# A change to a kernel

A Trainium2 kernel in raw Bass. Each change is traced through the code before it is run; then its result is given, and at the end why.

## The inputs

From the reference program:

~~~python
kernel_name = 'mk_vit_tower_d1_tok_img4096_r4_0de3b4'
~~~

The reference program's inputs, by name, type and shape:

~~~text
x: float32 [64, 128, 64, 2]
L0_tok_log_dt: float32 [128]
L0_tok_B: float32 [128, 64, 2]
L0_tok_inv_A_real: float32 [128, 64]
L0_tok_A_imag: float32 [128, 64]
L0_attn_wq: float32 [1024, 1024]
L0_attn_wk: float32 [256, 1024]
L0_attn_wv: float32 [256, 1024]
L0_attn_wo: float32 [1024, 1024]
L0_ffn_W_base: float32 [1024, 1024]
L0_ffn_b_base: float32 [1024]
L0_ffn_lora_A: float32 [16, 8, 1024]
L0_ffn_lora_B: float32 [16, 1024, 8]
L0_ffn_router_W: float32 [16, 1024]
L0_ffn_router_b: float32 [16]
L0_ffn_domain_prior: float32 [16]
L0_ffn_active: int32 [4]
~~~

## The kernel

This version passes the check below. Parts that the changes do not touch are left out, as marked.

~~~python
import math
from contextlib import ExitStack
import concourse.bass as bass
import numpy as np
from concourse import mybir
P = 128
ALU = mybir.AluOpType
ACT = mybir.ActivationFunctionType
AX_X = mybir.AxisListType.X
F32 = mybir.dt.float32
F16 = mybir.dt.float16
I32 = mybir.dt.int32
# ... lines 13 to 24 stand in the diff
TURN = 6.2831850
XS = 512.0
LSHIFT = 2.0 ** -20
# ... lines 28 to 30 left out
C_ID, C_Q, C_L0, C_MASK, C_COS, C_SIN, C_E, C_LAST = 0, 128, 129, 385, 513, 545, 577, 578 + 0
# ... lines 32 to 34 left out
def constants():
# ... lines 36 to 43 left out
    c[:, C_COS:C_COS + HD] = np.concatenate([cos, cos], 1).astype(np.float32) * LSHIFT
    c[:, C_SIN:C_SIN + HD] = np.concatenate([-sin, sin], 1).astype(np.float32) * LSHIFT
    c[0:NE, C_E] = np.arange(NE)
# ... lines 47 to 53 stand in the diff
        def pb(name, shape, dt=F32):
            return ctx.enter_context(nc.psum_tensor(name, shape, dt))
        ldt = sb("ldt", [P, 1])
        iar = sb("iar", [P, NS])
        aim = sb("aim", [P, NS])
        bri = sb("bri", [P, NS, 2])
        dt = sb("dt", [P, 1])
        ear = sb("ear", [P, NS])
# ... lines 62 to 68 stand in the diff
        wre = sb("wre", [P, L1 - 1, NS])
        wim = sb("wim", [P, L1 - 1, NS])
        tmp = sb("tmp", [P, 18, NS])
        gre = sb("gre", [P, L1, NS])
        gim = sb("gim", [P, L1, NS])
        mix = sb("mix", [P, 6, L1 - 1, NS])
        NT = 2 * L1 + 2
        tab_h = sb("tab_h", [P, NT, P])
        tab = sb("tab", [P, NT, P])
        tabc = sb("tabc", [P, 2, NT, CH])
        xc = sb("xc", [P, 2, CH // 2, NS, 2])
        xr = sb("xr", [P, 2, CH // 2, 2, NS])
        xs = sb("xs", [P, 2, CH // 2, 2, NS])
        u = sb("u", [P, 2, CH, L0])
# ... lines 83 to 92 stand in the diff
        s_xin = [sem(f"x_loaded{i}") for i in range(2)]
        s_kst = [sem(f"k_stored{i}") for i in range(2)]
        s_at = sem("act_table_step")
# ... lines 96 to 100 left out
        s_tabc = sem("chunk_tables")
        s_xs = sem("x_split")
        s_ct = sem("c_turned")
        s_u = sem("turns_ready")
        s_k = sem("whole_turns")
        s_f = sem("fraction_ready")
# ... lines 107 to 123 stand in the diff
            sp.dma_start(const[:, :], ident).then_inc(s_tabin, 16)
            sp.dma_start(ldt[:, :], log_dt.rearrange("(h a) -> h a", a=1)).then_inc(s_tabin, 16)
# ... lines 126 to 171 stand in the diff
            def step(ins):
                n[0] += 1
                ins.then_inc(s_at, 1)
# ... lines 175 to 180 left out
            for m in range(1, L1):
                step(nc.scalar.activation(wmag[:, m - 1], re[:, :], ACT.Exp, scale=float(m * L0)))
            act.wait_ge(s_dt, 11)
            step(nc.scalar.activation(sines[:, :, :], turns[:, :, :], ACT.Sin, scale=TURN))
            act.wait_ge(s_tt, 2)
# ... lines 186 to 244 stand in the diff
            def step(ins):
                n[0] += 1
                ins.then_inc(s_dt, 1)
                dve.wait_ge(s_dt, n[0])
            V = nc.vector
            TS, TT, STT = V.tensor_scalar, V.tensor_tensor, V.scalar_tensor_tensor
# ... lines 251 to 259 left out
            TS(whole[:, :, :], turns[:, :, :], ROUND, -ROUND, ALU.add, ALU.add).then_inc(s_whole, 1)
# ... lines 261 to 302 left out
            step(TS(tab_h[:, L1:2 * L1, 0:NS], gim[:, :], -1.0, None, ALU.mult))
            step(TS(tab_h[:, L1:2 * L1, NS:P], gim[:, :], -1.0, None, ALU.mult))
            step(V.tensor_copy(tab_h[:, NT - 2, 0:NS], re[:, :]))
# ... lines 306 to 403 stand in the diff
        def sb(name, shape, dt=F32):
            return ctx.enter_context(nc.sbuf_tensor(name, shape, dt))
# ... lines 406 to 414 stand in the diff
        acti = sb("acti", [P, NA], I32)
        actf = sb("actf", [P, NA])
        hot = sb("hot", [NE, NA])
        own = sb("own", [P, NA])
        sel = sb("sel", [P, 4, NA, R])
# ... lines 420 to 438 stand in the diff
        s_wlo = sem("weights_low")
        s_ps = sem("small_product")
        s_lbt = sem("lora_b_turned")
        s_cst = sem("constants_made")
        jobs = []
# ... lines 444 to 446 left out
        for i in range(NO):
            for a in range(2):
                jobs.append((raw_b, i, a, "o"))
        for i in range(NO):
# ... lines 451 to 468 stand in the diff
            sp.dma_start(prb[:, 0:1], w["prior"].rearrange("(e o) -> e o", o=1)).then_inc(s_small, 16)
            sp.dma_start(prb[:, 1:2], w["router_b"].rearrange("(e o) -> e o", o=1)).then_inc(s_small, 16)
# ... lines 471 to 511 stand in the diff
                ins.then_inc(s_sc, 1)
                dve.wait_ge(s_sc, n[0])
            def hot_step(ins):
# ... lines 515 to 522 stand in the diff
                scale_step(TS(p.bitcast(I32), m.bitcast(I32), 0x7F800000, None, ALU.bitwise_and))
# ... lines 524 to 529 stand in the diff
            hot_step(TS(own[:, :], actf[:, :], const[:, C_OWN:C_OWN + 1], None, ALU.is_equal))
            for i in range(4):
                hot_step(TT(sel[:, i], own[:, :].unsqueeze(2).to_broadcast([P, NA, R]),
                            const[:, C_DR:C_DR + R].unsqueeze(1).to_broadcast([P, NA, R]), ALU.mult))
# ... lines 534 to 588 stand in the diff
            ins.then_inc(s_ps, 1)
            for c in range(KC):
                nc.tensor.matmul(ps_ar[:, c, 0:NA * R], la[:, c * P:(c + 1) * P],
# ... lines 592 to 614 stand in the diff
            return ctx.enter_context(nc.sbuf_tensor(name, shape, dt))
        def pb(name, shape, dt=F32):
            return ctx.enter_context(nc.psum_tensor(name, shape, dt))
        const, id16, scal, mpow, shift = (keep[k] for k in ("const", "id16", "scal", "mpow", "shift"))
# ... lines 619 to 701 left out
        s_z = sem("z_scaled")
# ... lines 703 to 707 left out
        s_v = sem("v_taken")
# ... lines 709 to 725 left out
        def await_(eng, s, n):
            if some(n):
                eng.wait_ge(s, n)
        block = ctx.enter_context(nc.Block())
        @block.sync
        def _(sp):
            def turn(b, attention, qkv, norm, rest, finish):
                if norm:
                    await_(sp, s_xn, b + 2)
                    sp.dma_start(hin[:, :], tok_h[bass.ds(b + 2, 1)].rearrange("o t k -> (o t) k")).then_inc(s_hin, 16)
                if finish:
                    sp.wait_ge(s_lev, (b - 1) * 2)
                    sp.dma_start(out[bass.ds(b - 2, 1)].rearrange("o t k -> (o t) k"), r[:, :]).then_inc(s_out, 16)
                if attention:
                    await_(sp, s_wev, b * 2)
                    sp.dma_start(hres[:, :], tok_h[bass.ds(b, 1)].rearrange("o t k -> (o t) k")).then_inc(s_hres, 16)
            turns(sp, turn)
            sp.wait_ge(s_out, CB * 16)
        @block.gpsimd
        def _(pool):
            def turn(b, attention, qkv, norm, rest, finish):
# ... lines 747 to 752 left out
                def rope(j):
                    n, a, hs = b + 1, j % 2, 8 if j == 0 else 16
                    pool.wait_ge(s_rope, n * 3 + (j + 1))
                    nc.gpsimd.tensor_tensor(rope_a[:, a, 0:hs], rope_a[:, a, 0:hs], rope_b[:, a, 0:hs],
                                            ALU.add).then_inc(s_rope2, 1)
# ... lines 758 to 762 left out
                if attention:
                    pool.wait_ge(s_vev, b + 1)
                    await_(pool, s_pv, b * 2)
                    nc.gpsimd.tensor_tensor(v_cur[:, :], v_next[:, :], shift[:, :].to_broadcast([P, HKV * HD]),
                                            ALU.mult).then_inc(s_v, 1)
# ... lines 768 to 786 left out
                if rest:
                    pool.wait_ge(s_yn, b)
                    nc.gpsimd.tensor_tensor(r[:, :], r[:, :], keep["bias"][:, :], ALU.add).then_inc(s_bias, 1)
# ... lines 790 to 793 left out
        def _(act):
            A = nc.scalar.activation
            def turn(b, attention, qkv, norm, rest, finish):
                n, m, p = b + 1, b + 2, b - 1
                def exps(u):
# ... lines 799 to 802 left out
                    for g in range(GR):
                        ins = A(probs[:, u % 2, g], masked[:, u % 2, g], ACT.Exp, bias=negmax[:, u % 2, g:g + 1],
                                scale=-1.0, accum_out=sums[:, u % 2, g:g + 1])
                    ins.then_inc(s_exp, 1)
                def copy_turned(c, u):
# ... lines 808 to 810 left out
                    A(probs_t[:, u % 4], turned[:, :, :].rearrange("p g t -> p (g t)"), ACT.Copy).then_inc(s_tev, 1)
# ... lines 812 to 815 left out
                def heads_high(c):
# ... lines 817 to 820 left out
                    if c == "k":
                        src = rope_a[:, 0, 0:8].unsqueeze(2).to_broadcast([P, 8, 2, HD])
                        dst = heads[:, 4].rearrange("p h (s w d) -> p h s w d", s=2, w=2)[:, :, :, 0]
                    else:
                        src = rope_a[:, job % 2, c % 2 * 8:c % 2 * 8 + 8].unsqueeze(2).to_broadcast([P, 8, 2, HD])
# ... lines 826 to 834 left out
                def high(dst, bank, i, ready, count, free, used, done):
                    act.wait_ge(ready, count + (i + 1))
                    await_(act, free, used)
                    A(dst[:, 4 * i:4 * i + 4], bank[:, :].rearrange("p (c t) -> p c t", c=4), ACT.Copy).then_inc(done, 1)
# ... lines 839 to 906 left out
        def _(dve):
            V = nc.vector
            TS, TT, STT = V.tensor_scalar, V.tensor_tensor, V.scalar_tensor_tensor
            def col(i):
                return scal[:, i:i + 1]
            def turn(b, attention, qkv, norm, rest, finish):
# ... lines 913 to 971 left out
                def low(dst, hi, bank, i, s_hi, count, done):
                    dve.wait_ge(s_hi, count + (i + 1))
                    TT(dst[:, 4 * i:4 * i + 4], bank[:, :].rearrange("p (c t) -> p c t", c=4), hi[:, 4 * i:4 * i + 4],
                       ALU.subtract).then_inc(done, 1)
# ... lines 976 to 1053 left out
                if rest:
# ... lines 1055 to 1057 left out
                    V.tensor_reduce(lmax[:, :], logit[:, :], AX_X, ALU.max, negate=True).then_inc(s_lmax, 1)
                if attention:
                    invert(6)
                if rest:
                    dve.wait_ge(s_lexp, b)
                    V.reciprocal(lrec[:, :], lsum[:, :]).then_inc(s_zd, 1)
                    dve.wait_ge(s_zd, p * 4 + 2)
                    TS(alpha[:, :], lexp[:, :], lrec[:, 0:1], LSHIFT, ALU.mult, ALU.mult).then_inc(s_zd, 1)
                    dve.wait_ge(s_zd, p * 4 + 3)
                    TT(za[:, :].rearrange("p (a r) -> p a r", r=R), bank_b[0][:, 0:NA * R].rearrange("p (a r) -> p a r", r=R),
                       alpha[:, :].unsqueeze(2).to_broadcast([P, NA, R]), ALU.mult).then_inc(s_z, 1)
                    dve.wait_ge(s_z, b)
                    await_(dve, s_zt, p)
                    zb = za[:, :].unsqueeze(1).to_broadcast([P, 2, NA * R])
                    V.tensor_copy(zs[:, 0], zb).then_inc(s_zd, 1)
                    dve.wait_ge(s_zd, p * 4 + 4)
                    TT(zs[:, 1], zb, zs[:, 0], ALU.subtract).then_inc(s_zs, 1)
# ... lines 1075 to 1087 left out
        def _(pe):
            MM = nc.tensor.matmul
            idt = const[:, C_ID:C_ID + P]
            def turn(b, attention, qkv, norm, rest, finish):
# ... lines 1092 to 1108 left out
                def attend(c, a):
                    pe.wait_ge(s_tev, c * 8 + (4 * a + 4))
                    pe.wait_ge(s_v, c + 1)
# ... lines 1112 to 1132 left out
                at = tuple((lambda t: lambda c: t[:, c // 4, c % 4])(t) for t in (at_hi, at_lo))
# ... lines 1134 to 1147 left out
                def wo(j, part):
# ... lines 1149 to 1166 left out
                def ffn(j, part):
                    dense(bank_b[1 - j][:, :], yt, "b", slice(j * 512, (j + 1) * 512), part, s_ff)
# ... lines 1169 to 1174 left out
                if finish:
                    pe.wait_ge(s_z, f + 1)
# ... lines 1177 to 1251 left out
                if attention:
                    turn_probs(b, 5)
                if qkv:
# ... lines 1255 to 1264 stand in the diff
                    turn_norm(xn, bank_a[0], 1, s_xt)
                if attention:
                    turn_probs(b, 6)
# ... lines 1268 to 1275 left out
def vit_tower_kernel(nc, x, log_dt, b_re_im, inv_a, a_imag, wq, wk, wv, wo, wb, b_base, lora_a, lora_b,
                     router_w, router_b, prior, active, const_in, out):
    tok_h = nc.dram_tensor("tok_h", [CB, T, D], F32).ap()
    with ExitStack() as ctx:
        def sem(name):
            return ctx.enter_context(nc.semaphore(name))
# ... lines 1282 to 1297 stand in the diff
        'L0_ffn_router_b', 'L0_ffn_domain_prior', 'L0_ffn_active']
def kernel(**inputs):
    import numpy as _np
# ... lines 1301 to 1315 left out
~~~

## The check

Each version is built for the chip and then run in the instruction-level simulator with its race detector on. The run must end, and the outputs must be finite and agree with the reference within bounds. A version can fail by a data race, a semaphore race, a deadlock, NaN or inf, wrong values, a read of memory that it has not written, or a refusal by the build. The simulator fills memory that was never written with NaN and refuses most reads of bytes that still belong to an earlier tile. The race detector takes semaphore waits and drains, with what follows from them, as order. Queue order serves between TensorE's matmuls and transposes, except in the row-tile case below; on another engine it does not order a compute instruction's write after an earlier compute instruction's read, whatever the distance. It also counts as data races, when nothing orders them, two engines on one PSUM bank and 32-partition quadrant, reads included; two matmuls from different row tiles of one tiling mode into one bank and quadrant; and two Pool instructions in which different Q7 cores both read or both write the same 16 partitions, the cores being counted from each operand's start partition. A wait on an engine's compute instruction covers its earlier compute instructions. Most reads of SBUF or PSUM bytes last written under another tensor's name are refused, padding included.

## Change 1, to the kernel above

~~~diff
--- before.py
+++ after.py
@@ -13,12 +13,13 @@
 CB, T, NS, D = 64, 128, 64, 1024
 L0 = 256
 L1 = D // L0
-CH = 16
+CH = 8
 NCH = T // CH
 HQ, HKV, HD = 32, 8, 32
 GR = HQ // HKV
 KC = D // P
 NQKV = (HQ + 2 * HKV) * HD
+NQ, NO = NQKV // P, D // P
 NE, NA, R = 16, 4, 8
 AR = NA * R + NA
 ROUND = 12582912.0
@@ -47,7 +48,7 @@
     c[:, C_DR:C_DR + R] = (np.arange(P)[:, None] % R) == np.arange(R)[None, :]
     c[:, C_OWN] = np.arange(P) // R
     return c
-def token_kernel(nc, sem, x, log_dt, b_re_im, inv_a, a_imag, const, ident, tok_h):
+def token_kernel(nc, sem, x, log_dt, b_re_im, inv_a, a_imag, const, ident, w, tok_h):
     with ExitStack() as ctx:
         def sb(name, shape, dt=F32):
             return ctx.enter_context(nc.sbuf_tensor(name, shape, dt))
@@ -62,7 +63,7 @@
         re = sb("re", [P, NS])
         turns = sb("turns", [P, 8, NS])
         whole = sb("whole", [P, 8, NS])
-        sines = sb("sines", [P, 8, NS])
+        sines = whole
         e0 = sb("e0", [P, NS])
         th = sb("th", [P, NS])
         wmag = sb("wmag", [P, L1 - 1, NS])
@@ -83,10 +84,12 @@
         k = sb("k", [P, CH, L0])
         v = sb("v", [P, 2, CH, L0])
         z = sb("z", [P, 2, CH, L1, CB])
+        c2 = sb("c2", [P, CH, CB])
         z2 = sb("z2", [P, CH, L1, CB])
+        part_max = sb("part_max", [P, 2, NCH])
         kout = sb("kout", [P, 2, 4, 2, L0])
-        ct1 = pb("ct1", [P, CH, CB])
-        ct2 = pb("ct2", [P, CH, CB])
+        ct1 = pb("ct1", [P, 2, CH, CB])
+        ct2 = pb("ct2", [P, 2, CH, CB])
         kps = [pb(f"kps{i}", [P, 2, L0]) for i in range(4)]
         tps = [ct1, ct2]
         s_tabin = sem("tables_loaded")
@@ -107,17 +110,30 @@
         s_e = sem("decay_ready")
         s_sin = sem("sine_ready")
         s_v = sem("v_ready")
+        s_c2 = sem("second_c_copied")
         s_z1 = sem("z_first")
         s_z2 = sem("z_second")
         s_z = sem("z_ready")
         s_kp = sem("k_in_psum")
+        s_part = sem("maxima_of_parts")
         s_kev = sem("k_copied")
         x_v = x.rearrange("c (j e) n r -> e c j (n r)", e=2)
         out_v = tok_h.rearrange("c h (q e l) -> e c h q l", e=2, l=L0)
-        def load_x(eng, pair, r):
-            for e in range(2):
-                eng.dma_start(xc[e * CB:(e + 1) * CB, r],
-                              x_v[e, :, bass.ds(pair * CH + r * (CH // 2), CH // 2), :]).then_inc(s_xin[r], 16)
+        def chunks(eng, body):
+            body(-1, 1)
+            body(0, 0)
+            body(1, 1)
+            with eng.Fori(1, NCH // 2 - 2) as pair:
+                body(pair * 2, 0)
+                body(pair * 2 + 1, 1)
+            for ch in range(NCH - 4, NCH):
+                body(ch, ch % 2)
+        def exists(ch):
+            return not isinstance(ch, int) or 0 <= ch < NCH
+        def by_step(c):
+            return c.unsqueeze(2).to_broadcast([P, CH, L1, CB])
+        def by_column(row, r):
+            return tabc[:, r, row:row + L1].rearrange("p m h -> p h m").unsqueeze(3).to_broadcast([P, CH, L1, CB])
         block = ctx.enter_context(nc.Block())
         @block.sync
         def _(sp):
@@ -126,46 +142,56 @@
             sp.dma_start(iar[:, :], inv_a).then_inc(s_tabin, 16)
             sp.dma_start(aim[:, :], a_imag).then_inc(s_tabin, 16)
             sp.dma_start(bri[:, :, :], b_re_im).then_inc(s_tabin, 16)
-            for r in range(2):
-                load_x(sp, 0, r)
-            def back(pair, r):
-                ch = pair * 2 + r
+            def load_x(ch, r):
+                for e in range(2):
+                    sp.dma_start(xc[e * CB:(e + 1) * CB, r],
+                                 x_v[e, :, bass.ds(ch * (CH // 2), CH // 2), :]).then_inc(s_xin[r], 16)
+            load_x(0, 0)
+            load_x(1, 1)
+            at = 0
+            for name in ("wq", "wk", "wv"):
+                n = w[name].shape[0] // P
+                sp.dma_start(w["raw_a"][:, at:at + n], w[name].rearrange("(i p) k -> p i k", p=P)).then_inc(w["qkv_in"], 16)
+                at += n
+            for h in range(HQ):
+                at = h // 16 * 512 + h % GR * P + h // GR % 4 * HD
+                sp.dma_start(w["raw_b"][:, :, at:at + HD],
+                             w["wo"].rearrange("(i p) k -> p i k", p=P)[:, :, h * HD:(h + 1) * HD]).then_inc(w["wo_in"], 16)
+            def body(ch, r):
+                if isinstance(ch, int) and ch < 0:
+                    for c in (2, 3):
+                        sp.wait_ge(s_xs, c - 1)
+                        load_x(c, c % 2)
+                    return
+                if exists(ch + 4):
+                    sp.wait_ge(s_xs, ch + 3)
+                    load_x(ch + 4, r)
                 for g in range(CH // 4):
                     sp.wait_ge(s_kev, ch * CH + g * 4 + 4)
                     for e in range(2):
                         sp.dma_start(out_v[e, :, bass.ds(ch * CH + g * 4, 4)],
                                      kout[e * CB:(e + 1) * CB, g % 2]).then_inc(s_kst[g % 2], 16)
-            back(0, 0)
-            back(0, 1)
-            with sp.Fori(1, NCH // 2) as pair:
-                back(pair, 0)
-                back(pair, 1)
+            chunks(sp, body)
             for done in s_kst:
                 sp.wait_ge(done, T // 8 * 32)
         @block.gpsimd
         def _(pool):
-            def front(pair, r):
-                ch = pair * 2 + r
-                pool.wait_ge(s_tabc, ch + 1)
-                if not isinstance(pair, int) or pair >= 1:
-                    pool.wait_ge(s_v, ch - 1)
-                nc.gpsimd.tensor_tensor(
-                    u[:, r], const[:, C_L0:C_L0 + L0].unsqueeze(1).to_broadcast([P, CH, L0]),
-                    tabc[:, r, NT - 1].unsqueeze(2).to_broadcast([P, CH, L0]), ALU.mult).then_inc(s_u, 1)
-            def back(pair, r):
-                ch = pair * 2 + r
-                pool.wait_ge(s_z2, ch + 1)
-                pool.wait_ge(s_z1, ch + 1)
-                nc.gpsimd.tensor_tensor(z[:, r], z[:, r], z2[:, :], ALU.add).then_inc(s_z, 1)
-            front(0, 0)
-            front(0, 1)
-            back(0, 0)
-            with pool.Fori(1, NCH // 2) as pair:
-                front(pair, 0)
-                back(pair - 1, 1)
-                front(pair, 1)
-                back(pair, 0)
-            back(NCH // 2 - 1, 1)
+            def body(ch, r):
+                if not exists(ch + 1):
+                    return
+                nxt = 1 - r
+                pool.wait_ge(s_c2, ch + 2)
+                pool.wait_ge(s_tabc, ch + 2)
+                if exists(ch):
+                    pool.wait_ge(s_z, ch + 1)
+                nc.gpsimd.tensor_tensor(z2[:, :], by_step(c2[:, :, :]), by_column(L1, nxt), ALU.mult).then_inc(s_z2, 1)
+                pool.wait_ge(s_z2, ch + 2)
+                pool.wait_ge(s_z1, ch + 2)
+                nc.gpsimd.tensor_tensor(z[:, nxt], z[:, nxt], z2[:, :], ALU.add).then_inc(s_z, 1)
+            chunks(pool, body)
+            pool.wait_ge(w["s_mx"], 2)
+            nc.gpsimd.partition_all_reduce(w["mxa"][:, 0:2], w["mx"][:, 0:2], P,
+                                           bass.bass_isa.ReduceOp.max).then_inc(w["s_all"], 1)
         @block.scalar
         def _(act):
             n = [0]
@@ -186,59 +212,49 @@
             half = NT // 2
             for i in range(2):
                 nc.scalar.activation(tab[:, i * half:(i + 1) * half, :],
-                                     tps[i][:, :, :].rearrange("p a b -> p (a b)")[:, 0:half * P]
+                                     tps[i][:, :, :, :].rearrange("p r a b -> p (r a b)")[:, 0:half * P]
                                      .rearrange("p (a b) -> p a b", b=P), ACT.Copy).then_inc(s_tev, 1)
-            def split(pair, r):
-                ch = pair * 2 + r
-                act.wait_ge(s_xin[r], (pair + 1) * 32)
-                if not isinstance(pair, int) or pair >= 1:
+            def split(ch, r):
+                act.wait_ge(s_xin[r], (ch - r) * 16 + 32)
+                if exists(ch - 2):
                     act.wait_ge(s_ct, ch - 1)
                 src = xc[:, r].rearrange("p j n a -> p j a n")
                 nc.scalar.activation(xr[:, r], src, ACT.Copy)
                 nc.scalar.activation(xs[:, r, :, 0], xc[:, r, :, :, 1], ACT.Copy)
                 nc.scalar.activation(xs[:, r, :, 1], xc[:, r, :, :, 0], ACT.Copy).then_inc(s_xs, 1)
-                if not isinstance(pair, int) or pair < NCH // 2 - 1:
-                    act.wait_ge(s_xs, ch + 1)
-                    load_x(act, pair + 1, r)
-            def front(pair, r):
-                ch = pair * 2 + r
-                if not isinstance(pair, int) or pair >= 1:
-                    act.wait_ge(s_kp, (ch - 1) * CH)
-                act.wait_ge(s_tabc, ch + 1)
-                for h in range(CH):
-                    ins = nc.scalar.activation(v[:, r, h], const[:, C_L0:C_L0 + L0], ACT.Exp,
-                                               scale=tabc[:, r, NT - 2, h:h + 1])
-                ins.then_inc(s_e, 1)
-                act.wait_ge(s_f, ch + 1)
-                nc.scalar.activation(u[:, r], u[:, r], ACT.Sin, scale=TURN).then_inc(s_sin, 1)
-                if not isinstance(pair, int) or pair < NCH // 2 - 1:
-                    split(pair + 1, r)
-            def back(pair, r):
-                ch = pair * 2 + r
-                for h in range(CH):
-                    act.wait_ge(s_kp, ch * CH + h + 1)
-                    if h % 4 == 0 and (not isinstance(ch, int) or ch * 4 + h // 4 >= 2):
-                        act.wait_ge(s_kst[h // 4 % 2], (ch * 2 + h // 8) * 32)
-                    nc.scalar.activation(kout[:, h // 4 % 2, h % 4], kps[h % 4][:, :, :], ACT.Copy).then_inc(s_kev, 1)
+            def body(ch, r):
+                def decay(nxt):
+                    act.wait_ge(s_tabc, ch + 2)
+                    if exists(ch - 1):
+                        act.wait_ge(s_kp, ch * CH)
+                    for h in range(CH):
+                        ins = nc.scalar.activation(v[:, nxt, h], const[:, C_L0:C_L0 + L0], ACT.Exp,
+                                                   scale=tabc[:, nxt, NT - 2, h:h + 1])
+                    ins.then_inc(s_e, 1)
+                def sine(nxt):
+                    act.wait_ge(s_f, ch + 2)
+                    nc.scalar.activation(u[:, nxt], u[:, nxt], ACT.Sin, scale=TURN).then_inc(s_sin, 1)
+                def copies(h0, h1):
+                    for h in range(h0, h1):
+                        act.wait_ge(s_kp, ch * CH + h + 1)
+                        if h % 4 == 0 and (not isinstance(ch, int) or ch >= 1):
+                            act.wait_ge(s_kst[h // 4 % 2], ch * 32)
+                        nc.scalar.activation(kout[:, h // 4 % 2, h % 4], kps[h % 4][:, :, :], ACT.Copy).then_inc(s_kev, 1)
+                parts = (decay, sine) if r else (sine, decay)
+                if exists(ch):
+                    if exists(ch + 2):
+                        split(ch + 2, r)
+                if exists(ch + 1):
+                    parts[0](1 - r)
+                if exists(ch):
+                    copies(0, 3)
+                if exists(ch + 1):
+                    parts[1](1 - r)
+                if exists(ch):
+                    copies(3, CH)
             split(0, 0)
-            split(0, 1)
-            front(0, 0)
-            front(0, 1)
-            back(0, 0)
-            with act.Fori(1, NCH // 2 - 2) as pair:
-                front(pair, 0)
-                back(pair - 1, 1)
-                front(pair, 1)
-                back(pair, 0)
-            front(NCH // 2 - 2, 0)
-            back(NCH // 2 - 3, 1)
-            front(NCH // 2 - 2, 1)
-            back(NCH // 2 - 2, 0)
-            front(NCH // 2 - 1, 0)
-            back(NCH // 2 - 2, 1)
-            front(NCH // 2 - 1, 1)
-            back(NCH // 2 - 1, 0)
-            back(NCH // 2 - 1, 1)
+            split(1, 1)
+            chunks(act, body)
         @block.vector
         def _(dve):
             n = [0]
@@ -306,98 +322,84 @@
             step(V.tensor_copy(tab_h[:, NT - 2, NS:P], re[:, :]))
             V.tensor_copy(tab_h[:, NT - 1, NS:P], tab_h[:, NT - 1, 0:NS]).then_inc(s_tabh, 1)
             dve.wait_ge(s_tev, 2)
-            def first(x):
-                return isinstance(x, int) and x < 1
-            def chunk_tables(pair, r):
-                if not first(pair):
-                    dve.wait_ge(s_e, pair * 2 + r - 1)
-                    dve.wait_ge(s_u, pair * 2 + r - 1)
-                V.tensor_copy(tabc[:, r], tab[:, :, bass.ds(pair * 2 * CH + r * CH, CH)]).then_inc(s_tabc, 1)
-            def make_z(pair, r):
-                ch = pair * 2 + r
-                dve.wait_ge(s_ct, ch + 1)
-                dve.wait_ge(s_tabc, ch + 1)
-                if not first(pair):
-                    dve.wait_ge(s_kp, (ch - 1) * CH)
-                if not first(ch):
-                    dve.wait_ge(s_z, ch)
-                def spread(row):
-                    return tabc[:, r, row:row + L1].rearrange("p m h -> p h m").unsqueeze(3).to_broadcast([P, CH, L1, CB])
-                TT(z[:, r], ct1[:, :, :].unsqueeze(2).to_broadcast([P, CH, L1, CB]), spread(0), ALU.mult).then_inc(s_z1, 1)
-                TT(z2[:, :], ct2[:, :, :].unsqueeze(2).to_broadcast([P, CH, L1, CB]), spread(L1), ALU.mult).then_inc(s_z2, 1)
-            def fractions(pair, r):
-                ch = pair * 2 + r
-                dve.wait_ge(s_u, ch + 1)
-                TS(u[:, r], u[:, r], const[:, C_Q:C_Q + 1], None, ALU.add).then_inc(s_k, 1)
-                dve.wait_ge(s_k, 2 * ch + 1)
-                TS(k[:, :], u[:, r], ROUND, -ROUND, ALU.add, ALU.add).then_inc(s_k, 1)
-                dve.wait_ge(s_k, 2 * ch + 2)
-                TT(u[:, r], u[:, r], k[:, :], ALU.subtract).then_inc(s_f, 1)
-            def make_v(pair, r):
-                dve.wait_ge(s_e, pair * 2 + r + 1)
-                dve.wait_ge(s_sin, pair * 2 + r + 1)
-                TT(v[:, r], v[:, r], u[:, r], ALU.mult).then_inc(s_v, 1)
-            chunk_tables(0, 0)
-            chunk_tables(0, 1)
-            fractions(0, 0)
-            make_z(0, 0)
-            fractions(0, 1)
-            def two_chunks(pair):
-                chunk_tables(pair, 0)
-                make_v(pair - 1, 0)
-                make_z(pair - 1, 1)
-                fractions(pair, 0)
-                chunk_tables(pair, 1)
-                make_v(pair - 1, 1)
-                make_z(pair, 0)
-                fractions(pair, 1)
-            two_chunks(1)
-            with dve.Fori(2, NCH // 2) as pair:
-                two_chunks(pair)
-            make_v(NCH // 2 - 1, 0)
-            make_z(NCH // 2 - 1, 1)
-            make_v(NCH // 2 - 1, 1)
+            def body(ch, r):
+                nxt = 1 - r
+                if exists(ch + 1):
+                    if exists(ch - 1):
+                        dve.wait_ge(s_e, ch)
+                        dve.wait_ge(s_z2, ch)
+                    V.tensor_copy(tabc[:, nxt], tab[:, :, bass.ds((ch + 1) * CH, CH)]).then_inc(s_tabc, 1)
+                    dve.wait_ge(s_tabc, ch + 2)
+                    for h in range(CH):
+                        ins = TS(u[:, nxt, h], const[:, C_L0:C_L0 + L0], tabc[:, nxt, NT - 1, h:h + 1],
+                                 const[:, C_Q:C_Q + 1], ALU.mult, ALU.add)
+                    ins.then_inc(s_u, 1)
+                    dve.wait_ge(s_u, ch + 2)
+                    TS(k[:, :], u[:, nxt], ROUND, -ROUND, ALU.add, ALU.add).then_inc(s_k, 1)
+                    dve.wait_ge(s_k, ch + 2)
+                    TT(u[:, nxt], u[:, nxt], k[:, :], ALU.subtract).then_inc(s_f, 1)
+                if exists(ch):
+                    dve.wait_ge(s_e, ch + 1)
+                    dve.wait_ge(s_sin, ch + 1)
+                    TT(v[:, r], v[:, r], u[:, r], ALU.mult).then_inc(s_v, 1)
+                if exists(ch + 1):
+                    dve.wait_ge(s_ct, ch + 2)
+                    if exists(ch):
+                        dve.wait_ge(s_z2, ch + 1)
+                    V.tensor_copy(c2[:, :, :], ct2[:, nxt]).then_inc(s_c2, 1)
+                    if exists(ch - 1):
+                        dve.wait_ge(s_kp, ch * CH)
+                    TT(z[:, nxt], by_step(ct1[:, nxt]), by_column(0, nxt), ALU.mult).then_inc(s_z1, 1)
+                if exists(ch):
+                    for i, (raw, come, all_in) in enumerate(((w["raw_a"], w["qkv_in"], 48), (w["raw_b"], w["wo_in"], 16 * HQ))):
+                        if not isinstance(ch, int) or ch < 2:
+                            dve.wait_ge(come, all_in)
+                        n_part = raw.shape[1] * D // NCH
+                        V.tensor_reduce(part_max[:, i, bass.ds(ch, 1)],
+                                        raw[:, :, :].rearrange("p i k -> p (i k)")[:, bass.ds(ch * n_part, n_part)],
+                                        AX_X, ALU.max, apply_absolute_value=True).then_inc(s_part, 1)
+            chunks(dve, body)
+            dve.wait_ge(s_part, 2 * NCH)
+            for i in range(2):
+                V.tensor_reduce(w["mx"][:, i:i + 1], part_max[:, i], AX_X, ALU.max).then_inc(w["s_mx"], 1)
         @block.tensor
         def _(pe):
             idt = const[:, C_ID:C_ID + P]
             pe.wait_ge(s_tabh, 1)
             for i in range(NT):
                 half = NT // 2
-                ps = tps[i // half][:, :, :].rearrange("p a b -> p (a b)")
+                ps = tps[i // half][:, :, :, :].rearrange("p r a b -> p (r a b)")
                 ins = nc.tensor.transpose(ps[:, i % half * P:(i % half + 1) * P], tab_h[:, i], idt)
                 if i % half == half - 1:
                     ins.then_inc(s_tt, 1)
             pe.wait_ge(s_tev, 2)
-            def front(pair, r):
-                ch = pair * 2 + r
+            def turn_c(ch, r):
                 pe.wait_ge(s_xs, ch + 1)
-                if not isinstance(ch, int) or ch >= 1:
-                    pe.wait_ge(s_z2, ch)
+                if exists(ch - 2):
+                    pe.wait_ge(s_z1, ch - 1)
+                    pe.wait_ge(s_c2, ch - 1)
                 for j in range(CH // 2):
                     for src, dst in ((xr, ct1), (xs, ct2)):
-                        ins = nc.tensor.transpose(dst[:, 2 * j:2 * j + 2, :].rearrange("p a b -> p (a b)"),
+                        ins = nc.tensor.transpose(dst[:, r, 2 * j:2 * j + 2].rearrange("p a b -> p (a b)"),
                                                   src[:, r, j].rearrange("p a n -> p (a n)"), idt)
                 ins.then_inc(s_ct, 1)
-            def back(pair, r):
-                ch = pair * 2 + r
-                pe.wait_ge(s_z, ch + 1)
-                pe.wait_ge(s_v, ch + 1)
-                for h in range(CH):
-                    if not isinstance(ch, int) or ch * CH + h >= 4:
-                        pe.wait_ge(s_kev, ch * CH + (h - 3))
-                    for q in range(2):
-                        ins = nc.tensor.matmul(kps[h % 4][:, q], z[:, r, h, 2 * q:2 * q + 2].rearrange("p a b -> p (a b)"),
-                                               v[:, r, h], start=True, stop=True)
-                    ins.then_inc(s_kp, 1)
-            front(0, 0)
-            front(0, 1)
-            back(0, 0)
-            with pe.Fori(1, NCH // 2) as pair:
-                front(pair, 0)
-                back(pair - 1, 1)
-                front(pair, 1)
-                back(pair, 0)
-            back(NCH // 2 - 1, 1)
+            def body(ch, r):
+                if exists(ch):
+                    pe.wait_ge(s_z, ch + 1)
+                    pe.wait_ge(s_v, ch + 1)
+                    for h in range(CH):
+                        if h >= 4 or exists(ch - 1):
+                            pe.wait_ge(s_kev, ch * CH + (h - 3))
+                        for q in range(2):
+                            ins = nc.tensor.matmul(kps[h % 4][:, q], z[:, r, h, 2 * q:2 * q + 2].rearrange("p a b -> p (a b)"),
+                                                   v[:, r, h], start=True, stop=True)
+                        ins.then_inc(s_kp, 1)
+                    if exists(ch + 2):
+                        turn_c(ch + 2, r)
+                else:
+                    turn_c(0, 0)
+                    turn_c(1, 1)
+            chunks(pe, body)
 S_QKV, S_O, S_B, S_AR, S_LB, U_SC, U_O, U_B, U_AR, U_L, P_QKV, P_O, P_B, P_AR, P_LB, N_SCALES = range(16)
 def prepare_weights(nc, sem, w, keep):
     with ExitStack() as ctx:
@@ -406,9 +408,7 @@
         def pb(name, shape, dt=F32):
             return ctx.enter_context(nc.psum_tensor(name, shape, dt))
         const, id16, scal, mpow = keep["const"], keep["id16"], keep["scal"], keep["mpow"]
-        NQ, NO = NQKV // P, D // P
-        raw_a = sb("raw_a", [P, NQ, D])
-        raw_b = sb("raw_b", [P, NO, D])
+        raw_a, raw_b = w["raw_a"], w["raw_b"]
         spare = keep["b_lo"][:, :, :].rearrange("p c n -> p (c n)").bitcast(F32).rearrange("p (i n) -> p i n", i=4)
         la, rw, lbt = spare[:, 0], spare[0:NE, 1], spare[:, 2]
         lb = spare[:, 3].rearrange("p (c e r) -> p c e r", c=KC, e=NE)
@@ -420,19 +420,19 @@
         prb = sb("prb", [NE, 2])
         prw = sb("prw", [NE, 2, P])
         prs = sb("prs", [P, NA])
-        mx = sb("mx", [P, 5])
-        mxa = sb("mxa", [P, 5])
+        mx, mxa = w["mx"], w["mxa"]
         ring = [pb(f"wt{i}", [P, 4, P]) for i in range(4)]
         ps_ar = pb("ps_ar", [P, KC, AR])
         ps_b = pb("ps_b", [P, 2, 512])
         ps_p = pb("ps_p", [P, 2, NA])
-        s_in = [sem(f"weights_loaded{i}") for i in range(4)]
+        s_in = [w["qkv_in"], w["wo_in"], sem("w_base_loaded"), sem("lora_b_loaded")]
         s_small = sem("small_weights_loaded")
         s_hot = sem("one_hots_step")
         s_sel = sem("selection_ready")
-        s_mx = sem("maxima_by_partition")
-        s_all = sem("maxima")
+        s_all = w["s_all"]
+        s_lmx = sem("later_maxima_by_partition")
         s_sc = sem("scale_step")
+        s_pr = sem("priors_step")
         s_scal = [sem(f"scales_ready{i}") for i in range(4)]
         s_wt = sem("weights_turned")
         s_whi = sem("weights_high")
@@ -451,18 +451,10 @@
             for a in range(2):
                 jobs.append((raw_a, i, a, "b"))
         TENSOR = {"qkv": 0, "o": 1, "b": 2}
+        J_HOT, J_AR, J_LB, J_PICK, J_END = 8, 16, 2 * NQ, 2 * NQ + 6, 2 * NQ + 2 * NO
         block = ctx.enter_context(nc.Block())
         @block.sync
         def _(sp):
-            at = 0
-            for name in ("wq", "wk", "wv"):
-                n = w[name].shape[0] // P
-                sp.dma_start(raw_a[:, at:at + n], w[name].rearrange("(i p) k -> p i k", p=P)).then_inc(s_in[0], 16)
-                at += n
-            for h in range(HQ):
-                at = h // 16 * 512 + h % GR * P + h // GR % 4 * HD
-                sp.dma_start(raw_b[:, :, at:at + HD],
-                             w["wo"].rearrange("(i p) k -> p i k", p=P)[:, :, h * HD:(h + 1) * HD]).then_inc(s_in[1], 16)
             sp.dma_start(la[:, :], w["lora_a"].rearrange("e r k -> (e r) k")).then_inc(s_small, 16)
             sp.dma_start(rw[:, :], w["router_w"]).then_inc(s_small, 16)
             sp.dma_start(acti[:, :], w["active"].rearrange("(o a) -> o a", o=1).to_broadcast([P, NA])).then_inc(s_small, 16)
@@ -471,41 +463,50 @@
             sp.dma_start(keep["bias"][:, :], w["b_base"].rearrange("(o n) -> o n", o=1).to_broadcast([P, D])).then_inc(s_small, 16)
             for c in range(KC):
                 sp.dma_start(lb[:, c], w["lora_b"][:, c * P:(c + 1) * P, :].rearrange("e o r -> o e r")).then_inc(s_in[3], 16)
-            sp.wait_ge(s_wt, 2 * NQ)
-            sp.wait_ge(s_mx, 1)
-            sp.dma_start(raw_a[:, 0:NO], w["wb"].rearrange("(i p) k -> p i k", p=P)).then_inc(s_in[2], 16)
+            half = NO // 2
+            for i in range(2):
+                sp.wait_ge(s_wt, 2 * half * (i + 1))
+                sp.dma_start(raw_a[:, i * half:(i + 1) * half],
+                             w["wb"][i * half * P:(i + 1) * half * P].rearrange("(i p) k -> p i k", p=P)).then_inc(s_in[2], 16)
         @block.gpsimd
         def _(pool):
             nc.gpsimd.memset(mpow[:, :], -0.5)
             nc.gpsimd.memset(keep["shift"][:, :], LSHIFT).then_inc(s_cst, 1)
-            MAX = bass.bass_isa.ReduceOp.max
-            for i, cols in enumerate((slice(0, 1), slice(1, 2), slice(3, 5), slice(2, 3))):
-                pool.wait_ge(s_mx, i + 1)
-                nc.gpsimd.partition_all_reduce(mxa[:, cols], mx[:, cols], P, MAX).then_inc(s_all, 1)
+            pool.wait_ge(s_lmx, 1)
+            nc.gpsimd.partition_all_reduce(mxa[:, 2:3], mx[:, 2:3], P, bass.bass_isa.ReduceOp.max).then_inc(s_all, 1)
+            pool.wait_ge(s_lmx, 3)
+            nc.gpsimd.partition_all_reduce(mxa[:, 3:5], mx[:, 3:5], P, bass.bass_isa.ReduceOp.max).then_inc(s_all, 1)
         @block.scalar
         def _(act):
             nc.scalar.activation(id16[:, :], const[:, C_ID:C_ID + P], ACT.Copy).then_inc(s_cst, 1)
-            act.wait_ge(s_sc, 1)
-            nc.scalar.activation(prs[:, :], prs[:, :], ACT.Ln).then_inc(s_sc, 1)
+            def high(j):
+                raw, i, a, name = jobs[j]
+                if i == 0 and a == 0:
+                    act.wait_ge(s_scal[TENSOR[name]], 1)
+                act.wait_ge(s_wt, j + 1)
+                nc.scalar.activation(keep[name + "_hi"][:, 4 * a:4 * a + 4, i * P:(i + 1) * P], ring[j % 4][:, :, :],
+                                     ACT.Copy, scale=scal[:, S_QKV + TENSOR[name]:S_QKV + TENSOR[name] + 1]).then_inc(s_whi, 1)
+            for j in range(J_LB):
+                high(j)
             act.wait_ge(s_lbt, 1)
             nc.scalar.activation(lbt[:, :], ps_b[:, :, :].rearrange("p a b -> p (a b)"), ACT.Copy).then_inc(s_lbt, 1)
+            for j in range(J_LB, J_END):
+                high(j)
+            act.wait_ge(s_pr, 1)
+            nc.scalar.activation(prs[:, :], prs[:, :], ACT.Ln).then_inc(s_pr, 1)
             act.wait_ge(s_scal[3], 1)
             act.wait_ge(s_ps, 3)
             nc.scalar.activation(keep["lbs"][:, :], ps_b[:, :, :].rearrange("p a b -> p (a b)"), ACT.Copy,
                                  scale=scal[:, S_LB:S_LB + 1]).then_inc(s_lbt, 1)
             nc.scalar.activation(keep["ar_hi"][:, :, :], ps_ar[:, :, :], ACT.Copy,
                                  scale=scal[:, S_AR:S_AR + 1]).then_inc(s_lbt, 1)
-            for j, (raw, i, a, name) in enumerate(jobs):
-                if i == 0 and a == 0:
-                    act.wait_ge(s_scal[TENSOR[name]], 1)
-                act.wait_ge(s_wt, j + 1)
-                nc.scalar.activation(keep[name + "_hi"][:, 4 * a:4 * a + 4, i * P:(i + 1) * P], ring[j % 4][:, :, :],
-                                     ACT.Copy, scale=scal[:, S_QKV + TENSOR[name]:S_QKV + TENSOR[name] + 1]).then_inc(s_whi, 1)
+            for j in range(J_END, len(jobs)):
+                high(j)
         @block.vector
         def _(dve):
             V = nc.vector
             TS, TT, STT = V.tensor_scalar, V.tensor_tensor, V.scalar_tensor_tensor
-            n = [1]
+            n = [0]
             k = [0]
             def scale_step(ins):
                 n[0] += 1
@@ -515,8 +516,9 @@
                 k[0] += 1
                 ins.then_inc(s_hot, 1)
                 dve.wait_ge(s_hot, k[0])
-            def absmax(col, src, axis):
-                V.tensor_reduce(mx[:, col:col + 1], src, axis, ALU.max, apply_absolute_value=True).then_inc(s_mx, 1)
+            def absmax(col, src):
+                V.tensor_reduce(mx[:, col:col + 1], src, mybir.AxisListType.XY, ALU.max,
+                                apply_absolute_value=True).then_inc(s_lmx, 1)
             def powers(c0, c1):
                 m, p, s = mxa[:, c0:c1], scal[:, P_QKV + c0:P_QKV + c1], scal[:, c0:c1]
                 scale_step(TS(m, m, 2.0 ** -20, None, ALU.max))
@@ -524,6 +526,18 @@
                 scale_step(TS(s.bitcast(I32), p.bitcast(I32), -1.0, float((127 + 14 + 127) << 23), ALU.mult, ALU.add))
             def col(i):
                 return scal[:, i:i + 1]
+            def low(j):
+                raw, i, a, name = jobs[j]
+                dve.wait_ge(s_whi, j + 1)
+                cut = (slice(None), slice(4 * a, 4 * a + 4), slice(i * P, (i + 1) * P))
+                STT(keep[name + "_lo"][cut], ring[j % 4][:, :, :], col(S_QKV + TENSOR[name]), keep[name + "_hi"][cut],
+                    ALU.mult, ALU.subtract).then_inc(s_wlo, 1)
+            dve.wait_ge(s_all, 1)
+            powers(0, 1)
+            scale_step(TT(col(U_SC), col(P_QKV), col(P_QKV), ALU.mult))
+            TS(col(U_SC), col(U_SC), -1.0 / math.sqrt(HD) / 64.0, None, ALU.mult).then_inc(s_scal[0], 1)
+            for j in range(J_HOT):
+                low(j)
             dve.wait_ge(s_small, 96)
             hot_step(V.tensor_copy(actf[:, :], acti[:, :]))
             hot_step(TS(hot[:, :], actf[0:NE, :], const[0:NE, C_E:C_E + 1], None, ALU.is_equal))
@@ -534,55 +548,51 @@
             for i in range(2):
                 ins = TS(prw[:, i], const[0:NE, C_L0:C_L0 + P], 0.0, prb[:, i:i + 1], ALU.mult, ALU.add)
             ins.then_inc(s_sel, 1)
-            dve.wait_ge(s_in[0], 48)
-            absmax(0, raw_a[:, :, :], mybir.AxisListType.XY)
-            dve.wait_ge(s_ps, 1)
-            TS(prs[:, :], ps_p[:, 0], 1e-12, None, ALU.add).then_inc(s_sc, 1)
-            dve.wait_ge(s_sc, 2)
-            n[0] = 2
-            scale_step(TT(keep["lp"][:, :], prs[:, :], ps_p[:, 1], ALU.add))
-            dve.wait_ge(s_all, 1)
-            powers(0, 1)
-            scale_step(TT(col(U_SC), col(P_QKV), col(P_QKV), ALU.mult))
-            TS(col(U_SC), col(U_SC), -1.0 / math.sqrt(HD) / 64.0, None, ALU.mult).then_inc(s_scal[0], 1)
-            def low(j):
-                raw, i, a, name = jobs[j]
-                dve.wait_ge(s_whi, j + 1)
-                cut = (slice(None), slice(4 * a, 4 * a + 4), slice(i * P, (i + 1) * P))
-                STT(keep[name + "_lo"][cut], ring[j % 4][:, :, :], col(S_QKV + TENSOR[name]), keep[name + "_hi"][cut],
-                    ALU.mult, ALU.subtract).then_inc(s_wlo, 1)
-            dve.wait_ge(s_in[1], 16 * HQ)
-            absmax(1, raw_b[:, :, :], mybir.AxisListType.XY)
-            dve.wait_ge(s_ps, 3)
-            V.tensor_reduce(mx[:, 3:4], ps_ar[:, :, :], mybir.AxisListType.XY, ALU.max, apply_absolute_value=True)
-            absmax(4, ps_b[:, :, :], mybir.AxisListType.XY)
-            dve.wait_ge(s_all, 2)
+            for j in range(J_HOT, 2 * NQ):
+                low(j)
             powers(1, 2)
             STT(col(U_O), col(P_QKV), 2.0 ** -17, col(P_O), ALU.mult, ALU.mult).then_inc(s_scal[1], 1)
+            dve.wait_ge(s_ps, 1)
+            TS(prs[:, :], ps_p[:, 0], 1e-12, None, ALU.add).then_inc(s_pr, 1)
+            dve.wait_ge(s_in[2], 32)
+            absmax(2, raw_a[:, 0:NO, :])
+            for j in range(2 * NQ, J_PICK):
+                low(j)
+            dve.wait_ge(s_ps, 3)
+            absmax(3, ps_ar[:, :, :])
+            absmax(4, ps_b[:, :, :])
+            for j in range(J_PICK, J_END):
+                low(j)
             dve.wait_ge(s_all, 3)
+            powers(2, 3)
+            TS(col(U_B), col(P_B), 2.0 ** -14 / XS, None, ALU.mult).then_inc(s_scal[2], 1)
             powers(3, 5)
             scale_step(TS(col(U_AR), col(P_AR), 2.0 ** -14 / XS, None, ALU.mult))
             STT(col(U_L), col(P_AR), SCALING * 2.0 ** -17, col(P_LB), ALU.mult, ALU.mult).then_inc(s_scal[3], 1)
+            dve.wait_ge(s_pr, 2)
+            TT(keep["lp"][:, :], prs[:, :], ps_p[:, 1], ALU.add)
             dve.wait_ge(s_lbt, 4)
             for i in (1, 3):
                 rows = slice(32 * i, 32 * i + 32)
                 STT(keep["lbs"][rows, :], ps_b[rows].rearrange("p a b -> p (a b)"), scal[rows, S_LB:S_LB + 1],
                     keep["lbs"][rows, :], ALU.mult, ALU.subtract)
             STT(keep["ar_lo"][:, :, :], ps_ar[:, :, :], col(S_AR), keep["ar_hi"][:, :, :], ALU.mult, ALU.subtract)
-            for j in range(2 * NQ):
-                low(j)
-            dve.wait_ge(s_in[2], 16)
-            absmax(2, raw_a[:, 0:NO, :], mybir.AxisListType.XY)
-            for j in range(2 * NQ, 2 * NQ + 2 * NO):
-                low(j)
-            dve.wait_ge(s_all, 4)
-            powers(2, 3)
-            TS(col(U_B), col(P_B), 2.0 ** -14 / XS, None, ALU.mult).then_inc(s_scal[2], 1)
-            for j in range(2 * NQ + 2 * NO, len(jobs)):
+            for j in range(J_END, len(jobs)):
                 low(j)
         @block.tensor
         def _(pe):
             idt = const[:, C_ID:C_ID + P]
+            def turn(j):
+                raw, i, a, name = jobs[j]
+                if i == 0 and a == 0:
+                    pe.wait_ge(s_in[TENSOR[name]], {"qkv": 48, "o": 16 * HQ, "b": 32}[name])
+                if j >= 4:
+                    pe.wait_ge(s_wlo, j - 3)
+                for c in range(4):
+                    ins = nc.tensor.transpose(ring[j % 4][:, c], raw[:, i, (4 * a + c) * P:(4 * a + c + 1) * P], idt)
+                ins.then_inc(s_wt, 1)
+            for j in range(J_AR):
+                turn(j)
             pe.wait_ge(s_sel, 1)
             for i in range(2):
                 ins = nc.tensor.matmul(ps_p[:, i], prw[:, i], hot[:, :], start=True, stop=True)
@@ -592,23 +602,21 @@
                                  sel[:, 0].rearrange("p a r -> p (a r)"), start=True, stop=True)
                 ins = nc.tensor.matmul(ps_ar[:, c, NA * R:AR], rw[:, c * P:(c + 1) * P], hot[:, :], start=True, stop=True)
             ins.then_inc(s_ps, 1)
+            for j in range(J_AR, J_LB):
+                turn(j)
             pe.wait_ge(s_in[3], 16 * KC)
             for c in range(KC):
                 ins = nc.tensor.transpose(ps_b[:, c // 4, c % 4 * P:(c % 4 + 1) * P], lb[:, c].rearrange("p e r -> p (e r)"), idt)
             ins.then_inc(s_lbt, 1)
+            for j in range(J_LB, J_PICK):
+                turn(j)
             pe.wait_ge(s_lbt, 2)
             for i in range(2):
                 ins = nc.tensor.matmul(ps_b[:, i], sel[:, :, :, :].rearrange("p i a r -> p (i a r)"),
                                        lbt[:, i * 512:(i + 1) * 512], start=True, stop=True)
             ins.then_inc(s_ps, 1)
-            for j, (raw, i, a, name) in enumerate(jobs):
-                if i == 0 and a == 0:
-                    pe.wait_ge(s_in[TENSOR[name]], {"qkv": 48, "o": 16 * HQ, "b": 16}[name])
-                if j >= 4:
-                    pe.wait_ge(s_wlo, j - 3)
-                for c in range(4):
-                    ins = nc.tensor.transpose(ring[j % 4][:, c], raw[:, i, (4 * a + c) * P:(4 * a + c + 1) * P], idt)
-                ins.then_inc(s_wt, 1)
+            for j in range(J_PICK, len(jobs)):
+                turn(j)
 def tower(nc, sem, tok_h, keep, out):
     with ExitStack() as ctx:
         def sb(name, shape, dt=F32):
@@ -1255,10 +1263,10 @@
                     turn_heads(n, 1, [(s_sev, n * 5 + TURNED[0])])
                 if attention:
                     scores(7)
+                if rest:
+                    ffn(0, 1)
                 if qkv:
                     turn_heads(n, "k", [(s_sev, n * 5 + TURNED[1])])
-                if rest:
-                    ffn(0, 1)
                 if norm:
                     pe.wait_ge(s_xhi, m * 2 + 1)
                     pe.wait_ge(s_xlo, m * 2 + 1)
@@ -1282,16 +1290,23 @@
         def sb(name, shape, dt=F32):
             return ctx.enter_context(nc.sbuf_tensor(name, shape, dt))
         const = sb("const", [P, C_ALL])
-        token_kernel(nc, sem, x, log_dt, b_re_im, inv_a, a_imag, const, const_in, tok_h)
+        raw_scope = ctx.enter_context(ExitStack())
+        raw_a = raw_scope.enter_context(nc.sbuf_tensor("raw_a", [P, NQ, D], F32, side="right"))
+        raw_b = raw_scope.enter_context(nc.sbuf_tensor("raw_b", [P, NO, D], F32, side="right"))
+        weights = {"wq": wq, "wk": wk, "wv": wv, "wo": wo, "wb": wb, "b_base": b_base, "lora_a": lora_a,
+                   "lora_b": lora_b, "router_w": router_w, "router_b": router_b, "prior": prior, "active": active,
+                   "raw_a": raw_a, "raw_b": raw_b, "qkv_in": sem("qkv_loaded"), "wo_in": sem("wo_loaded"),
+                   "mx": sb("mx", [P, 5]), "mxa": sb("mxa", [P, 5]), "s_mx": sem("maxima_by_partition"),
+                   "s_all": sem("maxima")}
+        token_kernel(nc, sem, x, log_dt, b_re_im, inv_a, a_imag, const, const_in, weights, tok_h)
         keep = {"const": const, "id16": sb("id16", [P, P], F16), "scal": sb("scal", [P, N_SCALES]),
                 "mpow": sb("mpow", [P, 1]), "shift": sb("shift", [P, 1]), "bias": sb("bias", [P, D]), "lp": sb("lp", [P, NA]),
                 "lbs": sb("lbs", [P, D], F16)}
         for name, cols in (("qkv", NQKV), ("o", D), ("b", D), ("ar", AR)):
             for part in ("hi", "lo"):
                 keep[f"{name}_{part}"] = sb(f"{name}_{part}", [P, KC, cols], F16)
-        weights = {"wq": wq, "wk": wk, "wv": wv, "wo": wo, "wb": wb, "b_base": b_base, "lora_a": lora_a,
-                   "lora_b": lora_b, "router_w": router_w, "router_b": router_b, "prior": prior, "active": active}
         prepare_weights(nc, sem, weights, keep)
+        raw_scope.close()
         tower(nc, sem, tok_h, keep, out)
 _INS = ['x', 'L0_tok_log_dt', 'L0_tok_B', 'L0_tok_inv_A_real', 'L0_tok_A_imag', 'L0_attn_wq', 'L0_attn_wk', 'L0_attn_wv',
         'L0_attn_wo', 'L0_ffn_W_base', 'L0_ffn_b_base', 'L0_ffn_lora_A', 'L0_ffn_lora_B', 'L0_ffn_router_W',
~~~

### Trace

**Step 1, hunks in order.**
- CH goes 16 to 8, so NCH is 16. NQ=12 and NO=8 become globals.
- `token_kernel` takes `w`, and `sines = whole` aliases a buffer.
- New SBUF `c2` and `part_max`; `ct1`/`ct2` gain a two-slot axis; new `s_c2`, `s_part`; helpers `chunks`, `exists`, `by_step`, `by_column`.
- SP loads x and the raw weights. Pool makes z2, the sum and one all-reduce.
- ACT, DVE and PE bodies are restructured by chunk, and DVE adds partial maxima.
- `prepare_weights`: raw buffers, `mx`, `mxa` and `s_all` come from `w`; jobs are interleaved at 8, 16, 24, 30, 40; new `s_lmx`, `s_pr`; wb is loaded in halves.
- Tower PE: `ffn(0, 1)` moves before `turn_heads(n, "k", ...)`.
- Top level: raw buffers on the right side, closed before the tower.

**Step 2, loop cover.** `chunks` runs -1, 0, 1, then pairs 1..5 (chunks 2..11), then 12..15. In the Fori, `exists` is always true; the largest reach is 11+4=15 and the smallest 2-1=1. All indices are in range.

**Step 3, x loads.** Each chunk gives 32 to `s_xin[r]`. `(ch - r) * 16 + 32` gives 32 for chunks 0 and 1, 64 for 2 and 3, and 256 for 14. Can two loads of one slot mix? `load_x(ch + 4, r)` follows `sp.wait_ge(s_xs, ch + 3)`, the split of ch+2, which waited for its full count. In body(-1), chunks 2 and 3 wait for `s_xs` 1 and 2. Closed.

**Step 4, PSUM.** `ct1` is 2·8·64·4 = 4096 bytes, so one bank per slot; `ct2` is the same; four `kps` banks make eight. DVE reads ct slot `nxt` after `s_ct >= ch+2`. PE refills with `turn_c(ch, r)` after `s_z1` and `s_c2` reach ch-1, meaning chunk ch-2 was consumed. The first fill follows `s_tev` 2, so ACT has finished reading the table transposes. `kps[h % 4]` is rewritten after `s_kev >= ch*8+h-3`, exactly the copy four products earlier. No shared bank is left open.

**Step 5, tabc and the DVE's own reads.** Body(ch) rewrites `tabc[nxt]`, holding chunk ch-1. ACT's decay is covered by `s_e >= ch`, Pool's multiply by `s_z2 >= ch`. Could DVE's own `z_first` read of ch-1, issued in body(ch-2), still be open? Body(ch-1) waits `s_tabc >= ch+1` on a later DVE copy, which covers it. `u[nxt]` and `k` were last read in body(ch-1); `dve.wait_ge(s_tabc, ch + 2)` stands before their next writes.

**Step 6, c2, z2, z, v.**
- `c2` is rewritten after `s_z2 >= ch+1`, Pool's read of chunk ch.
- `z2` is rewritten after `s_z >= ch+1`, Pool's own add.
- `z[nxt]` is rewritten after `s_kp >= 8·ch`, all products through ch-1, which themselves followed `s_z`.
- `v[nxt]` in `decay` has the same `s_kp` wait; DVE's multiply into `v[:, r]` waits `s_e` and `s_sin` at ch+1.

Pool touches only SBUF, since DVE copies `ct2` into `c2` first. The operands of its multiply and add all start at partition 0 with three free dims. The pointer scalars of the new `TS` are both fp32. The orders hold.

**Step 7, cycles among the engines.** Take body c.
- ACT `split(c+2)` needs `s_ct >= c+1`, made by PE at the end of body(c-2).
- `sine` or `decay` needs DVE's opening section of body c, which needs `s_e >= c` from ACT body(c-2) and `s_z2 >= c`.
- `copies(0,3)` needs products of c: `s_v` from DVE body c, on `s_sin >= c+1` from ACT body(c-1), and `s_z` from Pool body(c-1), which needs `turn_c(c)`.
- DVE's `s_ct >= c+2` needs `turn_c(c+1)`, PE body(c-1), which needs the split in ACT body(c-1).
- ACT's `s_kst >= 32·c` needs SP body(c-1), whose `s_xs >= c+2` is also ACT body(c-1).

Every edge points backward, or forward within a body in an acyclic order. Chunk 15 drops its missing parts on every engine. Final `s_kst` is 16·32 = 512, equal to `T // 8 * 32`.

**Step 8, maxima.** Parts are 12288/16=768 and 8192/16=512 elements. Chunks 0 and 1 wait for 48 and 512, which cover all loads. `s_part` reaches 32 and the two reduces raise `s_mx` to 2 before Pool reads `mx`. `part_max` is fully written first.

**Step 9, the alias.** Does ACT's Sin overwrite `whole` while DVE reads it? ACT waits `s_dt` 11, since it needs the reduced `turns`. The subtraction lies in left-out lines. The printed wait is the natural cover, and the bytes keep one tensor name.

**Step 10, space.** The token tensors sum to 126984 bytes: up to `mix` 19720, `tab_h`+`tab` 10240, `tabc` 640, x buffers 12288, `u` 16384, `k` 8192, `v` 16384, `z` 16384, `c2` 2048, `z2` 8192, `part_max` 128, `kout` 16384. Raw adds 81920, giving 208904; `mx` and `mxa` add 40. The Trainium skill's SBUF size page gives about 208 KiB = 212992 usable. `C_ALL` is left out; columns begin at 578 and a few follow, near 2.4 KB. That makes about 211.3 KB, which fits narrowly. The unaliased 2048 bytes would not.

**Step 11, prepare.**
- PE turns 0..15; turn 15 needs `s_wlo` 12, reached after DVE's one-hots, which also raise `s_sel`.
- SP overwrites `raw_a[0:4]` after `s_wt` 8 (rows 0..3 turned) and `raw_a[4:8]` after 16.
- ACT copies `lbt` after 24 highs. PE turns 24..29 (needing `s_wlo` up to 26), then waits `s_lbt` 2. DVE's lows 24..29 come before its `s_ps >= 3`.
- `s_lmx` 1 and 3 feed `s_all` 2 and 3; DVE waits 1, then 3, and column 1 is covered by the first.
- ACT's Ln waits `s_pr` 1, and DVE reads `prs` at 2.
- ACT reads `ps_b` and `ps_ar` after `s_scal[3]`, which follows DVE's maxima; DVE returns at `s_lbt` 4. Meanwhile DVE reads only `ps_p`, another bank.
- b_lo, which holds `la`, `rw`, `lb` and `lbt`, is first written by low 40, after PE's uses.

No cycle and no unordered pair appears.

**Step 12, tower swap.** The same two PE pieces run in the other order. `ffn(0, 1)` targets `bank_b[1]`; the body of `dense` and the matching DVE order are left out. A cycle would need its input to depend on the k turn, and no printed line shows that.

**Step 13, weighing.** No fault follows from the printed lines. The riskiest new access is the rewrite of `tabc[nxt]` beside three readers, closed by `dve.wait_ge(s_z2, ch)`, `dve.wait_ge(s_e, ch)` and DVE's own `s_tabc` wait. The narrow space total and the hidden waits around the tower swap remain as residual risk. The forecast is a pass.

Verdict before the run: it passes the check (chance of passing: 76 in 100).

### Result

The version passed the check.

## Why change 1 passed

A near version was refused by the build:

~~~text
ValueError: I-249 (InstTensorTensor): ins[0], tensor 'ct2', is in PSUM, which the Pool engine (nc.gpsimd) cannot read or write, and the compiler refuses it. Issue this instruction on nc.vector or nc.scalar, or give it a tensor in SBUF
  line 175, in token_kernel: @block.gpsimd
  line 189, in _: chunks(pool, body)
  line 121, in chunks: body(-1, 1)
  line 185, in body: nc.gpsimd.tensor_tensor(z2[:, :], by_step(ct2, nxt), by_column(L1, nxt), ALU.mult).then_inc(s_z2, 1)
~~~

From that version to this one (the hunks that bear on the fault; 2 others are left out):

~~~diff
--- before.py
+++ after.py
@@ -110,4 +111,5 @@
         s_sin = sem("sine_ready")
         s_v = sem("v_ready")
+        s_c2 = sem("second_c_copied")
         s_z1 = sem("z_first")
         s_z2 = sem("z_second")
@@ -129,6 +131,6 @@
         def exists(ch):
             return not isinstance(ch, int) or 0 <= ch < NCH
-        def by_step(ct, r):
-            return ct[:, r].unsqueeze(2).to_broadcast([P, CH, L1, CB])
+        def by_step(c):
+            return c.unsqueeze(2).to_broadcast([P, CH, L1, CB])
         def by_column(row, r):
             return tabc[:, r, row:row + L1].rearrange("p m h -> p h m").unsqueeze(3).to_broadcast([P, CH, L1, CB])
@@ -179,9 +181,9 @@
                     return
                 nxt = 1 - r
-                pool.wait_ge(s_ct, ch + 2)
+                pool.wait_ge(s_c2, ch + 2)
                 pool.wait_ge(s_tabc, ch + 2)
                 if exists(ch):
                     pool.wait_ge(s_z, ch + 1)
-                nc.gpsimd.tensor_tensor(z2[:, :], by_step(ct2, nxt), by_column(L1, nxt), ALU.mult).then_inc(s_z2, 1)
+                nc.gpsimd.tensor_tensor(z2[:, :], by_step(c2[:, :, :]), by_column(L1, nxt), ALU.mult).then_inc(s_z2, 1)
                 pool.wait_ge(s_z2, ch + 2)
                 pool.wait_ge(s_z1, ch + 2)
@@ -343,7 +345,10 @@
                 if exists(ch + 1):
                     dve.wait_ge(s_ct, ch + 2)
+                    if exists(ch):
+                        dve.wait_ge(s_z2, ch + 1)
+                    V.tensor_copy(c2[:, :, :], ct2[:, nxt]).then_inc(s_c2, 1)
                     if exists(ch - 1):
                         dve.wait_ge(s_kp, ch * CH)
-                    TT(z[:, nxt], by_step(ct1, nxt), by_column(0, nxt), ALU.mult).then_inc(s_z1, 1)
+                    TT(z[:, nxt], by_step(ct1[:, nxt]), by_column(0, nxt), ALU.mult).then_inc(s_z1, 1)
                 if exists(ch):
                     for i, (raw, come, all_in) in enumerate(((w["raw_a"], w["qkv_in"], 48), (w["raw_b"], w["wo_in"], 16 * HQ))):
@@ -373,5 +378,5 @@
                 if exists(ch - 2):
                     pe.wait_ge(s_z1, ch - 1)
-                    pe.wait_ge(s_z2, ch - 1)
+                    pe.wait_ge(s_c2, ch - 1)
                 for j in range(CH // 2):
                     for src, dst in ((xr, ct1), (xs, ct2)):
~~~

The easiest place to break was Pool's new share of the z product, because the C transposes land in PSUM. The near version gave Pool `by_step(ct2, nxt)`, and the build refused it: `ins[0], tensor 'ct2', is in PSUM, which the Pool engine (nc.gpsimd) cannot read or write`. The deciding rule comes from the message, and the Trainium skill's PSUM page states the same: GpSimd cannot touch PSUM.

Here `V.tensor_copy(c2[:, :, :], ct2[:, nxt]).then_inc(s_c2, 1)` moves the slot into SBUF on DVE, after `s_ct >= ch + 2`, and Pool reads `by_step(c2[:, :, :])` after `s_c2 >= ch + 2`.

The single `c2` buffer needs its own guard. `dve.wait_ge(s_z2, ch + 1)` keeps the copy for chunk ch+1 behind Pool's multiply for chunk ch. PE's refill moves from `s_z2` to `pe.wait_ge(s_c2, ch - 1)`, since the last reader of `ct2` is now the DVE copy; `s_z1` still covers `ct1`.

The `sines = whole` alias saves 2048 bytes a partition, as much as `c2` takes. That it was done to make room is likely.

On a chip. No chip run of this version is shown, and a pass in the simulator leaves that open.

The trace in hindsight. The forecast was right. Step 6 decided it: it noted that Pool touches only SBUF because DVE copies `ct2` first, and closed `c2` with the `s_z2` wait. Step 4 closed the refill of `ct2` with `s_c2`. Step 9 rested on left-out lines for the subtraction that reads `whole`, step 10 on an estimate of `C_ALL`, and step 12 on the hidden waits of the tower. The result settles these in the simulator only: the build found space, and no race or deadlock was reported. Step 13 named `tabc` as the riskiest access, while the near run points to the operand of Pool's multiply.

To carry over. When an elementwise step moves to Pool, check the memory of every operand; if a PSUM source is first copied to SBUF, check that the copy waits for Pool's last read and that the PSUM refill waits for the copy.
